# A change to a kernel

A Trainium2 kernel in raw Bass. Each change is traced through the code before it is run; then its result is given, and at the end why.

## The inputs

From the reference program:

~~~python
kernel_name = 'mk_adj_resnorm_d4_adj_r2_2b3fbe'
~~~

The reference program's inputs, by name, type and shape:

~~~text
x: float32 [2048, 128]
adj: float32 [2048, 2048]
L0_gnn_gat_W: float32 [3, 128, 128]
L0_gnn_gat_a: float32 [3, 256, 1]
L0_gnn_edge_Wih: float32 [384, 128]
L0_gnn_edge_Whh: float32 [384, 128]
L0_gnn_edge_bih: float32 [384]
L0_gnn_edge_bhh: float32 [384]
L0_gnn_node_Wih: float32 [384, 128]
L0_gnn_node_Whh: float32 [384, 128]
L0_gnn_node_bih: float32 [384]
L0_gnn_node_bhh: float32 [384]
L1_gnn_neigh_W: float32 [128, 128]
L1_gnn_lin_W: float32 [128, 256]
L2_gnn_weight: float32 [128, 128]
L2_gnn_a_l: float32 [128]
L2_gnn_a_r: float32 [128]
L2_gnn_b: float32 [128]
L3_gnn_gcn_w: float32 [128, 128]
L3_gnn_gcn_b: float32 [128]
L3_gnn_ln_g: float32 [128]
L3_gnn_ln_b: float32 [128]
L3_gnn_w_in: float32 [128, 512]
L3_gnn_conv_w: float32 [256, 4]
L3_gnn_conv_b: float32 [256]
L3_gnn_w_xp: float32 [256, 40]
L3_gnn_w_dt: float32 [8, 256]
L3_gnn_b_dt: float32 [256]
L3_gnn_A_log: float32 [256, 16]
L3_gnn_D_skip: float32 [256]
L3_gnn_w_out: float32 [256, 128]
~~~

## The kernel

This version passes the check below. Parts that the changes do not touch are left out, as marked.

~~~python
from contextlib import ExitStack
import numpy as np
import concourse.bass as bass
from concourse import mybir
ALU = mybir.AluOpType
ACT = mybir.ActivationFunctionType
AXL = mybir.AxisListType
F32 = mybir.dt.float32
BF16 = mybir.dt.bfloat16
I32 = mybir.dt.int32
P = 128
N = 2048
NT = N // P
CH = 512
NCH = N // CH
HEADS = 3
ROWS = 1 + 2 * 3 * HEADS
MASKED = 9.0e15
DI = 2
STATES = 16
DTR = 8
TAPS = 4
PAD = 4
# ... lines 24 to 30 left out
BIGW = QT0 + 4 * CH
# ... lines 32 to 38 left out
def gnn_program(nc, t, out):
    ctx = ExitStack()
    with ctx:
        ctx.enter_context(nc.allow_non_contiguous_dma(reason="small weight vectors, laid out once"))
        def sb(name, shape, dt=F32):
            return ctx.enter_context(nc.sbuf_tensor(name, shape, dt))
        def sem(name):
            return ctx.enter_context(nc.semaphore(name))
        big = sb("big", [P, BIGW])
        PS = ctx.enter_context(nc.psum_tensor("PS", [P, 8, CH], F32))
        at_dram = nc.dram_tensor("at_dram", (N, N), F32, kind="Internal").ap()
        e_dram = nc.dram_tensor("e_dram", (6, N), F32, kind="Internal").ap()
        b_dram = nc.dram_tensor("b_dram", (NCH, STATES, CH), F32, kind="Internal").ap()
        ns = sb("ns", [P, N])
        es = sb("es", [P, N])
        wt = sb("wt", [P, 15, P])
# ... lines 55 to 73 left out
        mv = sb("mv", [P, NT, 2])
        rstd = sb("rstd", [P, NT])
# ... lines 76 to 90 left out
        def region(at, words):
            return big[:, at:at + words]
        X = region(X0, N).rearrange("p (t f) -> p t f", f=P)
        XT = region(XT0, N)
        AT = region(0, NT * N).rearrange("p (t i) -> p t i", i=N)
        SC = region(SC0, 4 * N)
# ... lines 97 to 135 left out
        var_ready, std_ready, x_ready = sem("var_ready"), sem("std_ready"), sem("x_ready")
# ... lines 137 to 150 left out
        a_mm, a_ev, g_mm, g_ev, h_ready, ht_mm, ht_ev = (sem("a_mm"), sem("a_ev"), sem("g_mm"), sem("g_ev"), sem("h_ready"),
                                                         sem("ht_mm"), sem("ht_ev"))
        conv_mm, u_ready, zp_mm, zg_ready = sem("conv_mm"), sem("u_ready"), sem("zp_mm"), sem("zg_ready")
        dbc_mm, dbc_ev, piece_ev, sub_mm = sem("dbc_mm"), sem("dbc_ev"), sem("piece_ev"), sem("sub_mm")
        dt_mm, sp_abs, sp_exp, sp_ln, dt_ready, du_ready = (sem("dt_mm"), sem("sp_abs"), sem("sp_exp"), sem("sp_ln"),
                                                            sem("dt_ready"), sem("du_ready"))
        b_out, b_in = sem("b_out"), [sem("b_in0"), sem("b_in1")]
        da_ready, dbu_ready, scan_done, state_saved = sem("da_ready"), sem("dbu_ready"), sem("scan_done"), sem("state_saved")
        c_mm, cc_ready, hcd_ready, hcp_ready = sem("c_mm"), sem("cc_ready"), sem("hcd_ready"), sem("hcp_ready")
        h_var, h_log, h_root, o_var, o_log, o_root = (sem("h_var"), sem("h_log"), sem("h_root"), sem("o_var"), sem("o_log"),
                                                      sem("o_root"))
        skip_mm, y_mm, y_done, yg_ready, o_mm, o_added = (sem("skip_mm"), sem("y_mm"), sem("y_done"), sem("yg_ready"),
                                                          sem("o_mm"), sem("o_added"))
        block = ctx.enter_context(nc.Block())
        def transpose_into(bank, col, src):
            return nc.tensor.transpose(PS[:, bank, col:col + P], src, ident[:])
        H1, AHT = SC[:, 0:N], SC[:, N:2 * N]
# ... lines 168 to 172 left out
        w_out, gcn_b, ones_row = wt[:, 7:9, :], wt[0:1, 9, :], wt[0:1, 10, :]
        def strip(c, j, n=1):
            return AT[:, j:j + n, c * CH:(c + 1) * CH]
        sc_pairs = [SC[:, k * 2 * CH:(k + 1) * 2 * CH].rearrange("p (b t) -> p b t", b=DI) for k in range(8)]
        hs, hc, dbu = sc_pairs[0:3], sc_pairs[3:5], sc_pairs[5:8]
        cwb = SC[:, 14 * CH:16 * CH].rearrange("p (d k) -> p d k", k=TAPS)
        ahg, cc = XT[:, 0:CH], XT[:, CH:2 * CH]
        hcp = XT[:, 2 * CH:4 * CH].rearrange("p (b t) -> p b t", b=DI)
        u = ns[:, 0:2 * CH].rearrange("p (b t) -> p b t", b=DI)
        wconv = ns[:, 2 * CH:4 * CH].rearrange("p (k d) -> p k d", k=TAPS)
        hT = es
        bb = [strip(0, 0, 4), strip(0, 4, 4)]
        zg, dt_, du = [strip(0, 8, 2), strip(1, 0, 2)], [strip(0, 10, 2), strip(1, 2, 2)], [strip(0, 12, 2), strip(1, 4, 2)]
        pieces = [region(14 * N + CH // 2 * s, CH // 2).bitcast(BF16) for s in range(2)]
        dbc = region(15 * N, CH)
        xo = [strip(1, 6 + c)[:, 0, :].rearrange("p (s f) -> p s f", f=P) for c in range(NCH)]
        ag_tiles = ahg.rearrange("p (s f) -> p s f", f=P)
# ... lines 190 to 192 left out
        STEPS = STATES * NCH
        POOLS = (1, 4, 6)
        def on_pool(k):
            return k % 8 in POOLS and k < STEPS - 3
        def pool_before(k):
            return sum(on_pool(i) for i in range(k))
        def dve_before(k):
            return k - pool_before(k)
        xtiles = X.rearrange("p t f -> p (t f)")
        SPLIT = 1536
        def act_copy(o, i, **kw):
            return nc.scalar.activation(o, i, ACT.Copy, **kw)
        def later_loads(sp):
            sp.dma_start(dgt[:], t["L2_gnn_weight"]).then_inc(w2_in, 16)
            sp.wait_ge(gru_out, 10)
            sp.dma_start(b2b, t["L2_gnn_b"].partition_broadcast(P)).then_inc(b2_in, 16)
            sp.dma_start(gcn_w, t["L3_gnn_gcn_w"]).then_inc(w3_in, 16)
            sp.dma_start(w_in, t["L3_gnn_w_in"].rearrange("k (b m) -> k b m", m=P)).then_inc(w3_in, 16)
# ... lines 211 to 220 left out
            sp.dma_start(w_dt[96 + DTR:97 + DTR, :], t["L3_gnn_b_dt"].rearrange("(o f) -> o f", o=1)).then_inc(w4_in, 16)
            sp.wait_ge(x_ready, 12)
            sp.dma_start(cwb, t["L3_gnn_conv_w"].partition_broadcast(P)).then_inc(cw_in, 16)
            out_tiles = out.rearrange("(t p) f -> p t f", p=P)
            def store(c):
                sp.wait_ge(x_ready, 12 + c + 1 if c < NCH - 1 else 12 + NCH + 1)
                sp.dma_start(out_tiles[:, 4 * c:4 * c + 4, :], xo[c]).then_inc(out_sem, 16)
            for c in range(NCH):
                sp.wait_ge(dbc_ev, c + 1)
                sp.dma_start(b_dram[c], dbc[0:STATES, :]).then_inc(b_out, 16)
                sp.wait_ge(b_out, 16 * (c + 1))
                for r in range(4):
                    group = 4 * c + r
                    if group >= 2:
                        sp.wait_ge(dbu_ready, 4 * group - 4)
                    sp.dma_start(bb[group % 2], b_dram[c, 4 * r:4 * r + 4, :].partition_broadcast(P)).then_inc(b_in[group % 2], 16)
                    if r == 2 and c:
                        store(c - 1)
            store(NCH - 1)
            sp.wait_ge(out_sem, 64)
        def later_pool(pool):
            nc.gpsimd.memset(sel[:], 0.0).then_inc(sel_ready, 1)
            nc.gpsimd.memset(neg[:], 0.0).then_inc(neg_ready, 1)
            for p in range(3):
                pool.wait_ge(sel_ready, p + 1)
                nc.gpsimd.affine_select(out=sel[:], in_=sel[:], compare_op=ALU.not_equal, fill=1.0,
                                        base=-(32 * p + STATES), pattern=[[-1, STATES], [0, P]],
# ... lines 248 to 267 left out
            def make_du(c):
                pool.wait_ge(dt_ready, 2 * c + 2)
                pool.wait_ge(u_ready, 2 * c + 2)
                if c >= 2:
                    pool.wait_ge(dbu_ready, STATES * (c - 1))
                nc.gpsimd.tensor_tensor(du[c % 2], dt_[c % 2], u, ALU.mult).then_inc(du_ready, 1)
            def make_dbu(k):
                c, n = k // STATES, k % STATES
                group = k // 4
                if n == 0:
                    pool.wait_ge(du_ready, c + 1)
                if k % 4 == 0:
                    pool.wait_ge(b_in[group % 2], 16 * (group // 2 + 1))
                if k == 2:
                    pool.wait_ge(wconv_ready, 1)
                if k >= 3:
                    pool.wait_ge(scan_done, 2 * (k - 2))
                nc.gpsimd.tensor_tensor(dbu[k % 3], du[c % 2], bb[group % 2][:, k % 4, :].unsqueeze(1).to_broadcast([P, DI, CH]),
                                        ALU.mult).then_inc(dbu_ready, 1)
            def weigh(k):
                pool.wait_ge(scan_done, 2 * (k + 1))
                pool.wait_ge(cc_ready, pool_before(k + 1))
                if pool_before(k):
                    before = max(i for i in range(k) if on_pool(i))
                    pool.wait_ge(y_mm, before + 1)
                nc.gpsimd.tensor_tensor(hcp, cc.unsqueeze(1).to_broadcast([P, DI, CH]), hs[k % 3],
                                        ALU.mult).then_inc(hcp_ready, 1)
            make_du(0)
            for k in range(3):
# ... lines 297 to 304 left out
        def later_act(act):
# ... lines 306 to 309 left out
            def xt_copy(r, q, bank):
                act.wait_ge(xt_mm, 4 * r + q + 1)
                act_copy(XT[:, q * CH:(q + 1) * CH], PS[:, bank, :]).then_inc(xt_ev, 1)
            def evac(mm, count, dst, q, bank, done):
                act.wait_ge(mm, count)
                act_copy(dst[:, q * CH:(q + 1) * CH], PS[:, bank, :]).then_inc(done, 1)
# ... lines 316 to 380 left out
            for q in range(4):
                root(2, q)
            def a_copy(c, bank):
                act.wait_ge(a_mm, c + 1)
                if c:
                    act.wait_ge(ht_mm, c)
                act_copy(ahg, PS[:, bank, :]).then_inc(a_ev, 1)
            def relu(c, bank):
                act.wait_ge(g_mm, c + 1)
                nc.scalar.activation(ahg, PS[:, bank, :], ACT.Relu).then_inc(g_ev, 1)
            def inverse_root(ready, count, first, tiles, step, done):
                act.wait_ge(ready, count)
                cols = slice(first, first + tiles)
                nc.scalar.activation(rstd[:, cols], mv[:, cols, 1], ACT.Ln, bias=cst[:, 0:1]).then_inc(step, 1)
                act.wait_ge(step, count)
                nc.scalar.activation(rstd[:, cols], rstd[:, cols], ACT.Exp, scale=-0.5).then_inc(done, 1)
            def ht_copy(c, bank):
                act.wait_ge(ht_mm, c + 1)
                nc.scalar.activation(hT[:, c * CH:(c + 1) * CH], PS[:, bank, :], ACT.Identity, scale=ln_g[:],
                                     bias=ln_b[:]).then_inc(ht_ev, 1)
            def u_out(c, b, bank):
                act.wait_ge(conv_mm, 2 * c + b + 1)
                if c:
                    act.wait_ge(du_ready, c)
                    act.wait_ge(skip_mm, c)
                nc.scalar.activation(u[:, b, :], PS[:, bank, :], ACT.Silu, bias=conv_b[:, b:b + 1]).then_inc(u_ready, 1)
            def z_out(c, b, bank):
                act.wait_ge(zp_mm, 2 * c + b + 1)
                if c >= 2:
                    act.wait_ge(o_mm, c - 1)
                nc.scalar.activation(zg[c % 2][:, b, :], PS[:, bank, :], ACT.Silu).then_inc(zg_ready, 1)
            def dbc_copy(c, bank):
                act.wait_ge(dbc_mm, c + 1)
                act.wait_ge(ones_in_dbc, 1)
                if c:
                    act.wait_ge(b_out, 16 * c)
                    act.wait_ge(dt_mm, 2 * c)
                act_copy(dbc[0:104, :], PS[0:104, bank, :]).then_inc(dbc_ev, 1)
            def piece(c, p, bank):
                if p:
                    act.wait_ge(sub_mm, 2 * c + p)
                elif c >= 2:
                    act.wait_ge(c_mm, STATES * (c - 1))
                act_copy(pieces[c % 2][0:96, :], PS[0:96, bank, :]).then_inc(piece_ev, 1)
            def dt_abs(c, b, bank):
                act.wait_ge(dt_mm, 2 * c + b + 1)
                if c >= 2:
                    act.wait_ge(du_ready, c - 1)
                nc.scalar.activation(dt_[c % 2][:, b, :], PS[:, bank, :], ACT.Abs).then_inc(sp_abs, 1)
            def dt_log(c, b):
                act.wait_ge(sp_abs, 2 * c + b + 1)
                v = dt_[c % 2][:, b, :]
                nc.scalar.activation(v, v, ACT.Exp, scale=-1.0).then_inc(sp_exp, 1)
                act.wait_ge(sp_exp, 2 * c + b + 1)
                nc.scalar.activation(v, v, ACT.Ln, bias=1.0).then_inc(sp_ln, 1)
            def exp_and_log():
                nc.scalar.preload_act_table_set("natural_log_exp_and_others")
            def decay(j):
                k, b = j // 2, j % 2
                c, n = k // STATES, k % STATES
                if n == 0:
                    act.wait_ge(dt_ready, 2 * c + b + 1)
                if j >= 3:
                    act.wait_ge(scan_done, j - 2)
                nc.scalar.activation(PS[:, 5 + j % 3, :], dt_[c % 2][:, b, :], ACT.Exp,
                                     scale=na[:, b, n:n + 1]).then_inc(da_ready, 1)
            def c_copy(k):
                act.wait_ge(c_mm, k + 1)
                act.wait_ge(hcp_ready, pool_before(k))
                act_copy(cc, PS[:, 4, :]).then_inc(cc_ready, 1)
            def save_state(k):
                act.wait_ge(scan_done, 2 * (k + 1))
                act_copy(state[:, k % STATES, :], hs[k % 3][:, :, CH - 1]).then_inc(state_saved, 1)
            a_copy(0, 0)
            relu(0, 2)
            act.wait_ge(h_var, 1)
            nc.scalar.activation(rstd[:, 0:4], mv[:, 0:4, 1], ACT.Sqrt, bias=cst[:, 0:1]).then_inc(h_root, 1)
            act.sem_inc(h_log, 1)
            ht_copy(0, 3)
# ... lines 460 to 470 left out
                dt_log(0, b)
            piece(0, 2, 4)
            a_copy(1, 1)
            def prepare(c, n):
                if n == 0:
                    relu(c, 0)
                elif n == 1:
                    inverse_root(h_var, c + 1, 4 * c, 4, h_log, h_root)
                elif n == 2:
                    ht_copy(c, 0)
                elif n == 5:
                    u_out(c, 0, 0)
                elif n == 6:
                    u_out(c, 1, 1)
                elif n == 7:
                    for b in range(DI):
                        z_out(c, b, b)
                    exp_and_log()
                elif n == 8:
                    dbc_copy(c, 0)
                    piece(c, 0, 0)
                elif n == 9:
                    dt_abs(c, 0, 1)
                    piece(c, 1, 0)
                    dt_log(c, 0)
                elif n == 10:
                    piece(c, 2, 0)
                elif n == 11:
                    dt_abs(c, 1, 0)
                    dt_log(c, 1)
                elif n == 15 and c + 1 < NCH:
                    a_copy(c + 1, 1)
            for j in range(3):
                decay(j)
            for k in range(STEPS):
                c, n = k // STATES, k % STATES
                for j in (2 * k + 3, 2 * k + 4):
                    if j < 2 * STEPS:
                        decay(j)
                if on_pool(k):
                    c_copy(k)
                if c < NCH - 1:
                    save_state(k)
                    prepare(c + 1, n)
                if c and n == 2:
                    inverse_root(o_var, c, 4 * (c - 1), 4, o_log, o_root)
            for half in range(2):
                inverse_root(o_var, NCH + half, 4 * (NCH - 1) + 2 * half, 2, o_log, o_root)
        def later_pe(pe):
            def xt_fill(r, q, bank, src):
                for b in range(4):
                    m = transpose_into(bank, b * P, src[:, 4 * q + b, :])
                m.then_inc(xt_mm, 1)
# ... lines 524 to 559 left out
            def x_transpose(q):
                pe.wait_ge(x_ready, q + 1)
                xt_fill(1, q, 4 + q, X)
            def features(q):
                pe.wait_ge(xt_ev, 4 + q + 1)
                tiles_product(q, 4 + q, XT, wt[:, 12, :], l1_h)
# ... lines 566 to 633 left out
            def a_part(c, bank, first, last):
                for jt in range(first, last):
                    m = nc.tensor.matmul(PS[:, bank, :], X[:, jt, :], AT[:, jt, c * CH:(c + 1) * CH], start=(jt == 0),
                                         stop=(jt == NT - 1))
                if last == NT:
                    m.then_inc(a_mm, 1)
            def gcn(c, bank):
                pe.wait_ge(a_ev, c + 1)
                nc.tensor.matmul(PS[:, bank, :], ones_row, gcn_b.unsqueeze(1).to_broadcast([1, 4, P]), start=True, stop=False)
                for s in range(4):
                    m = nc.tensor.matmul(PS[:, bank, s * P:(s + 1) * P], ahg[:, s * P:(s + 1) * P], gcn_w, start=False,
                                         stop=(s == 3))
                m.then_inc(g_mm, 1)
            def h_fill(c, bank):
                pe.wait_ge(h_ready, c + 1)
                for s in range(4):
                    m = transpose_into(bank, s * P, ag_tiles[:, s, :])
                m.then_inc(ht_mm, 1)
            def conv_part(c, b, bank, shifts):
                pe.wait_ge(ht_ev, c + 1)
                for s in shifts:
                    skip = s if c == 0 else 0
                    m = nc.tensor.matmul(PS[:, bank, skip:CH], wconv[:, TAPS - 1 - s, b * P:(b + 1) * P],
                                         hT[:, c * CH + skip - s:(c + 1) * CH - s], start=(s == 0), stop=(s == TAPS - 1))
                if shifts[-1] == TAPS - 1:
                    m.then_inc(conv_mm, 1)
            def z_product(c, b, bank):
                nc.tensor.matmul(PS[:, bank, :], w_in[:, 2 + b, :], hT[:, c * CH:(c + 1) * CH], start=True,
                                 stop=True).then_inc(zp_mm, 1)
            def dbc_product(c, bank):
                pe.wait_ge(u_ready, 2 * c + 2)
                for b in range(DI):
                    m = nc.tensor.matmul(PS[0:104, bank, :], xps[:, b, :], u[:, b, :], start=(b == 0), stop=(b == 1))
                m.then_inc(dbc_mm, 1)
            def take_off(c, p, bank):
                pe.wait_ge(piece_ev, 3 * c + p + 1)
                nc.tensor.matmul(PS[0:96, bank, :], neg[64 * p:96, :], pieces[c % 2][64 * p:96, :], start=False, stop=True,
                                 skip_group_check=True).then_inc(sub_mm, 1)
            def dt_product(c, b, bank):
                pe.wait_ge(dbc_ev, c + 1)
                nc.tensor.matmul(PS[:, bank, :], w_dt[96:97 + DTR, b * P:(b + 1) * P], dbc[96:97 + DTR, :], start=True,
                                 stop=True).then_inc(dt_mm, 1)
            def out_product(c, bank, half, done):
                for s in half:
                    for b in range(DI):
                        m = nc.tensor.matmul(PS[:, bank, s * P:(s + 1) * P], zg[c % 2][:, b, s * P:(s + 1) * P], w_out[:, b, :],
                                             start=(b == 0), stop=(b == 1))
                m.then_inc(done, 1)
            def spread(k):
                c = k // STATES
                if k % STATES == 0:
                    pe.wait_ge(piece_ev, 3 * (c + 1))
                if k:
                    if on_pool(k - 1):
                        pe.wait_ge(cc_ready, pool_before(k))
                    else:
                        pe.wait_ge(hcd_ready, dve_before(k))
                nc.tensor.matmul(PS[:, 4, :], sel[:, k % STATES, :], pieces[c % 2][0:96, :], start=True,
                                 stop=True).then_inc(c_mm, 1)
            def add_up(k):
                c, n = k // STATES, k % STATES
                if n == 0:
                    if c:
                        pe.wait_ge(y_done, c)
                    for b in range(DI):
                        m = nc.tensor.matmul(PS[:, 2 + b, :], dg[:, b, :], u[:, b, :], start=True, stop=False)
                    m.then_inc(skip_mm, 1)
                if on_pool(k):
                    pe.wait_ge(hcp_ready, pool_before(k + 1))
                    v = hcp
                else:
                    pe.wait_ge(hcd_ready, dve_before(k + 1))
                    v = hc[dve_before(k) % 2]
                for b in range(DI):
                    m = nc.tensor.matmul(PS[:, 2 + b, :], ident[:], v[:, b, :], start=False, stop=(n == STATES - 1))
                m.then_inc(y_mm, 1)
            for q in range(4):
                pe.wait_ge(x_ready, 8 + q + 1)
                a_part(0, 0, 4 * q, 4 * q + 4)
            pe.wait_ge(w3_in, 16 * 9)
# ... lines 714 to 731 left out
            a_part(1, 1, 8, 9)
            take_off(0, 1, 4)
            a_part(1, 1, 9, NT)
            pe.wait_ge(sel_ready, 4)
            pe.wait_ge(zg_ready, 2)
            pe.wait_ge(dg_ready, 1)
            def prepare(c, n):
                if n == 0:
                    gcn(c, 0)
                elif n == 2:
                    h_fill(c, 0)
                elif n == 3:
                    conv_part(c, 0, 0, range(0, 2))
                elif n == 4:
                    conv_part(c, 0, 0, range(2, 4))
                elif n == 5:
                    if c >= 2:
                        pe.wait_ge(o_added, c - 1)
                    conv_part(c, 1, 1, range(0, 2))
                elif n == 6:
                    conv_part(c, 1, 1, range(2, 4))
                    pe.wait_ge(u_ready, 2 * c + 1)
                    z_product(c, 0, 0)
                elif n == 7:
                    pe.wait_ge(u_ready, 2 * c + 2)
                    z_product(c, 1, 1)
                elif n == 8:
                    pe.wait_ge(zg_ready, 2 * c + 1)
                    dbc_product(c, 0)
                elif n == 9:
                    pe.wait_ge(zg_ready, 2 * c + 2)
                    dt_product(c, 0, 1)
                    take_off(c, 0, 0)
                elif n == 10:
                    take_off(c, 1, 0)
                elif n == 11:
                    pe.wait_ge(piece_ev, 3 * (c + 1))
                    dt_product(c, 1, 0)
                if 11 <= n and c + 1 < NCH:
                    if n == 11:
                        pe.wait_ge(dt_ready, 2 * c + 1)
                    cuts = (0, 3, 6, 9, 13, 16)
                    a_part(c + 1, 1, cuts[n - 11], cuts[n - 10])
            for k in range(STEPS):
                c, n = k // STATES, k % STATES
                spread(k)
                if k:
                    add_up(k - 1)
                if c < NCH - 1:
                    prepare(c + 1, n)
                if c and n == 1:
                    pe.wait_ge(yg_ready, c)
                    if c < NCH - 1:
                        pe.wait_ge(a_ev, c + 2)
                    out_product(c - 1, 1, range(4), o_mm)
            add_up(STEPS - 1)
            for half in range(2):
                pe.wait_ge(yg_ready, NCH + half)
                out_product(NCH - 1, half, range(2 * half, 2 * half + 2), o_mm)
        def later_dve(dve, link):
            def norm(k, v, ready, residual):
                def scale(q):
                    dve.wait_ge(std_ready, 4 * k + q + 1)
# ... lines 795 to 817 left out
            def add_bank(q):
                return nc.vector.tensor_tensor(xtiles[:, q * CH:(q + 1) * CH], PS[:, 4 + q, :],
                                               xtiles[:, q * CH:(q + 1) * CH], ALU.add)
# ... lines 821 to 912 left out
            nc.vector.tensor_copy(xps[:, :, 96:104], w_xp[:, :, 0:DTR]).then_inc(xps_ready, 1)
            dve.wait_ge(a_mm, 1)
            nc.vector.memset(dbc[96:97 + DTR], 1.0).then_inc(ones_in_dbc, 1)
            def spread_of(v, first, count, done):
                for i in range(count):
                    m = nc.vector.bn_stats(stats[:, first + i, :], v[:, i, :])
                link(m)
                for i in range(count):
                    m = nc.vector.bn_aggr(mv[:, first + i, :], stats[:, first + i, :])
                m.then_inc(done, 1)
            def rescale(v, first, count, ready):
                for i in range(count):
                    m = nc.vector.tensor_scalar(v[:, i, :], v[:, i, :], mv[:, first + i, 0:1], rstd[:, first + i:first + i + 1],
                                                ALU.subtract, ALU.mult)
                m.then_inc(ready, 1)
            def h_spread(c):
                dve.wait_ge(g_ev, c + 1)
                spread_of(ag_tiles, 4 * c, 4, h_var)
            def h_rescale(c):
                dve.wait_ge(h_root, c + 1)
                rescale(ag_tiles, 4 * c, 4, h_ready)
            def softplus(c, b, bank):
                dve.wait_ge(sp_ln, 2 * c + b + 1)
                v = dt_[c % 2][:, b, :]
                nc.vector.scalar_tensor_tensor(v, PS[:, bank, :], 0.0, v, ALU.max, ALU.add).then_inc(dt_ready, 1)
            def scan(k):
                c, n = k // STATES, k % STATES
                dve.wait_ge(dbu_ready, k + 1)
                if k >= 3:
                    dve.wait_ge(state_saved, min(k - 2, STEPS - STATES))
                    if on_pool(k - 3):
                        dve.wait_ge(hcp_ready, pool_before(k - 2))
                    else:
                        dve.wait_ge(hcd_ready, dve_before(k - 2))
                if c:
                    dve.wait_ge(state_saved, k - STATES + 1)
                for b in range(DI):
                    j = 2 * k + b
                    dve.wait_ge(da_ready, j + 1)
                    nc.vector.tensor_tensor_scan(hs[k % 3][:, b, :], PS[:, 5 + j % 3, :], dbu[k % 3][:, b, :],
                                                 state[:, n, b:b + 1] if c else 0.0, ALU.mult, ALU.add).then_inc(scan_done, 1)
            def weigh(k):
                dve.wait_ge(scan_done, 2 * (k + 1))
                dve.wait_ge(c_mm, k + 1)
                own = dve_before(k)
                if own >= 2:
                    before = [i for i in range(k) if not on_pool(i)][-2]
                    dve.wait_ge(y_mm, before + 1)
                nc.vector.tensor_tensor(hc[own % 2], PS[:, 4, :].unsqueeze(1).to_broadcast([P, DI, CH]), hs[k % 3],
                                        ALU.mult).then_inc(hcd_ready, 1)
            def gated(c, cols, done):
                nc.vector.tensor_tensor(zg[c % 2][:, :, cols], PS[:, 2:4, cols], zg[c % 2][:, :, cols], ALU.mult).then_inc(done, 1)
            def residual(c, bank, first, count, done):
                tile = 4 * c + first
                link(nc.vector.tensor_tensor(xo[c][:, first:first + count, :],
                                             PS[:, bank, first * P:(first + count) * P].rearrange("p (s f) -> p s f", f=P),
                                             X[:, tile:tile + count, :], ALU.add))
            h_spread(0)
            dve.wait_ge(h_root, 1)
            link(nc.vector.reciprocal(rstd[:, 0:4], rstd[:, 0:4]))
            rescale(ag_tiles, 0, 4, h_ready)
            for b in range(DI):
                softplus(0, b, 6 + b)
            scan(0)
            for k in range(STEPS):
                c, n = k // STATES, k % STATES
                if k + 1 < STEPS:
                    scan(k + 1)
                if not on_pool(k):
                    weigh(k)
                if c < NCH - 1:
                    if n == 1:
                        h_spread(c + 1)
                    elif n == 2:
                        h_rescale(c + 1)
                    elif n == 10:
                        softplus(c + 1, 0, 1)
                    elif n == 12:
                        softplus(c + 1, 1, 0)
                if c:
                    if n == 0:
                        dve.wait_ge(y_mm, STATES * c)
                        dve.wait_ge(zg_ready, 2 * c)
                        nc.vector.tensor_tensor(zg[(c - 1) % 2], PS[:, 2:4, :], zg[(c - 1) % 2], ALU.mult).then_inc(yg_ready, 1)
                        dve.wait_ge(yg_ready, c)
                        dve.sem_inc(y_done, 1)
                    elif n == 2:
                        dve.wait_ge(o_mm, c)
                        tile = 4 * (c - 1)
                        nc.vector.tensor_tensor(xo[c - 1], PS[:, 1, :].rearrange("p (s f) -> p s f", f=P), X[:, tile:tile + 4, :],
                                                ALU.add).then_inc(o_added, 1)
                        dve.wait_ge(o_added, c)
                        spread_of(xo[c - 1], tile, 4, o_var)
                    elif n == 3:
                        dve.wait_ge(o_root, c)
                        rescale(xo[c - 1], 4 * (c - 1), 4, x_ready)
            last = NCH - 1
            dve.wait_ge(y_mm, STEPS)
            for half in range(2):
                gated(last, slice(half * CH // 2, (half + 1) * CH // 2), yg_ready)
            for half in range(2):
                dve.wait_ge(o_mm, last + half + 1)
                residual(last, half, 2 * half, 2, o_added)
                spread_of(xo[last][:, 2 * half:2 * half + 2, :], 4 * last + 2 * half, 2, o_var)
            for half in range(2):
                dve.wait_ge(o_root, last + half + 1)
                rescale(xo[last][:, 2 * half:2 * half + 2, :], 4 * last + 2 * half, 2, x_ready)
        @block.sync
        def _(sp):
            sp.dma_start(X, x_tiles).then_inc(x_in, 16)
# ... lines 1023 to 1063 left out
        def _(pool):
            nc.gpsimd.memset(ident[:], 0.0).then_inc(ident_ready, 1)
            nc.gpsimd.memset(cst[:, 0:1], 1e-5).then_inc(ident_ready, 1)
            nc.gpsimd.memset(cst[:, 1:2], 1.0).then_inc(ident_ready, 1)
            nc.gpsimd.memset(smask[:, 0], 0.0).then_inc(ident_ready, 1)
            nc.gpsimd.memset(smask[:, 1], 1.0).then_inc(ident_ready, 1)
            pool.wait_ge(ident_ready, 5)
            nc.gpsimd.affine_select(out=ident[:], in_=ident[:], compare_op=ALU.not_equal, fill=1.0, base=0,
                                    pattern=[[-1, P]], channel_multiplier=1).then_inc(ident_ready, 1)
            nc.gpsimd.memset(comb[0:ROWS], 0.0).then_inc(comb_ready, 1)
            for p in range(3):
                pool.wait_ge(comb_ready, p + 1)
                nc.gpsimd.affine_select(out=comb[0:ROWS], in_=comb[0:ROWS], compare_op=ALU.not_equal, fill=-1.0,
                                        base=-(1 + 3 * p), pattern=[[-9, 2], [-1, 3]],
                                        channel_multiplier=1).then_inc(comb_ready, 1)
            later_pool(pool)
# ... lines 1080 to 1291 left out
            def link(ins):
                count[0] += 1
                ins.then_inc(dch, 1)
                dve.wait_ge(dch, count[0])
# ... lines 1296 to 1446 left out
_INS = ["x", "adj", "L0_gnn_gat_W", "L0_gnn_gat_a", "L0_gnn_edge_Wih", "L0_gnn_edge_Whh", "L0_gnn_edge_bih",
# ... lines 1448 to 1451 left out
def kernel(**inputs):
# ... lines 1453 to 1458 left out
    for name in _INS:
        a = _np.ascontiguousarray(inputs[name])
        arrays[f"in_{name}"] = a
        aps[name] = nc.dram_tensor(f"in_{name}", a.shape, _mybir.dt.from_np(a.dtype), kind="ExternalInput").ap()
    out = nc.dram_tensor("out_x", (N, P), F32, kind="ExternalOutput").ap()
# ... lines 1464 to 1467 left out
~~~

## The check

Each version is built for the chip and then run in the instruction-level simulator with its race detector on. The run must end, and the outputs must be finite and agree with the reference within bounds. A version can fail by a data race, a semaphore race, a deadlock, NaN or inf, wrong values, a read of memory that it has not written, or a refusal by the build. The simulator fills memory that was never written with NaN and refuses most reads of bytes that still belong to an earlier tile.

## Change 1, to the kernel above

~~~diff
--- before.py
+++ after.py
@@ -48,7 +48,7 @@
         PS = ctx.enter_context(nc.psum_tensor("PS", [P, 8, CH], F32))
         at_dram = nc.dram_tensor("at_dram", (N, N), F32, kind="Internal").ap()
         e_dram = nc.dram_tensor("e_dram", (6, N), F32, kind="Internal").ap()
-        b_dram = nc.dram_tensor("b_dram", (NCH, STATES, CH), F32, kind="Internal").ap()
+        b_dram = nc.dram_tensor("b_dram", (NCH, 2 * STATES, CH), F32, kind="Internal").ap()
         ns = sb("ns", [P, N])
         es = sb("es", [P, N])
         wt = sb("wt", [P, 15, P])
@@ -155,8 +155,9 @@
         dt_mm, sp_abs, sp_exp, sp_ln, dt_ready, du_ready = (sem("dt_mm"), sem("sp_abs"), sem("sp_exp"), sem("sp_ln"),
                                                             sem("dt_ready"), sem("du_ready"))
         b_out, b_in = sem("b_out"), [sem("b_in0"), sem("b_in1")]
+        c_in = [sem("c_in%d" % r) for r in range(4)]
         da_ready, dbu_ready, scan_done, state_saved = sem("da_ready"), sem("dbu_ready"), sem("scan_done"), sem("state_saved")
-        c_mm, cc_ready, hcd_ready, hcp_ready = sem("c_mm"), sem("cc_ready"), sem("hcd_ready"), sem("hcp_ready")
+        c_mm, hcd_ready, hcp_ready = sem("c_mm"), sem("hcd_ready"), sem("hcp_ready")
         h_var, h_log, h_root, o_var, o_log, o_root = (sem("h_var"), sem("h_log"), sem("h_root"), sem("o_var"), sem("o_log"),
                                                       sem("o_root"))
         skip_mm, y_mm, y_done, yg_ready, o_mm, o_added = (sem("skip_mm"), sem("y_mm"), sem("y_done"), sem("yg_ready"),
@@ -176,8 +177,9 @@
         sc_pairs = [SC[:, k * 2 * CH:(k + 1) * 2 * CH].rearrange("p (b t) -> p b t", b=DI) for k in range(8)]
         hs, hc, dbu = sc_pairs[0:3], sc_pairs[3:5], sc_pairs[5:8]
         cwb = SC[:, 14 * CH:16 * CH].rearrange("p (d k) -> p d k", k=TAPS)
-        ahg, cc = XT[:, 0:CH], XT[:, CH:2 * CH]
-        hcp = XT[:, 2 * CH:4 * CH].rearrange("p (b t) -> p b t", b=DI)
+        ahg = XT[:, 0:CH]
+        hcp = [XT[:, 2 * CH:4 * CH].rearrange("p (b t) -> p b t", b=DI), strip(1, 14, 2)]
+        cc = [strip(1, 10 + r)[:, 0, :] for r in range(4)]
         u = ns[:, 0:2 * CH].rearrange("p (b t) -> p b t", b=DI)
         wconv = ns[:, 2 * CH:4 * CH].rearrange("p (k d) -> p k d", k=TAPS)
         hT = es
@@ -198,6 +200,11 @@
             return sum(on_pool(i) for i in range(k))
         def dve_before(k):
             return k - pool_before(k)
+        def sums_at(k):
+            return [i for i in (k - 2, k - 1) if 0 <= i < STEPS and on_pool(i) == (i == k - 2)]
+        sum_order = [i for k in range(STEPS + 2) for i in sums_at(k)]
+        def sums_with(k):
+            return sum_order.index(k) + 1
         xtiles = X.rearrange("p t f -> p (t f)")
         SPLIT = 1536
         def act_copy(o, i, **kw):
@@ -227,13 +234,21 @@
                 sp.dma_start(out_tiles[:, 4 * c:4 * c + 4, :], xo[c]).then_inc(out_sem, 16)
             for c in range(NCH):
                 sp.wait_ge(dbc_ev, c + 1)
-                sp.dma_start(b_dram[c], dbc[0:STATES, :]).then_inc(b_out, 16)
+                sp.dma_start(b_dram[c], dbc[0:2 * STATES, :]).then_inc(b_out, 16)
                 sp.wait_ge(b_out, 16 * (c + 1))
+                if c == 0:
+                    sp.wait_ge(a_mm, 2)
                 for r in range(4):
                     group = 4 * c + r
                     if group >= 2:
                         sp.wait_ge(dbu_ready, 4 * group - 4)
                     sp.dma_start(bb[group % 2], b_dram[c, 4 * r:4 * r + 4, :].partition_broadcast(P)).then_inc(b_in[group % 2], 16)
+                    for k in range(4 * group, 4 * group + 4):
+                        if on_pool(k):
+                            p, row = pool_before(k), STATES + k % STATES
+                            if p >= 4:
+                                sp.wait_ge(hcp_ready, p - 3)
+                            sp.dma_start(cc[p % 4], b_dram[c, row].partition_broadcast(P)).then_inc(c_in[p % 4], 16)
                     if r == 2 and c:
                         store(c - 1)
             store(NCH - 1)
@@ -285,12 +300,13 @@
                 nc.gpsimd.tensor_tensor(dbu[k % 3], du[c % 2], bb[group % 2][:, k % 4, :].unsqueeze(1).to_broadcast([P, DI, CH]),
                                         ALU.mult).then_inc(dbu_ready, 1)
             def weigh(k):
+                p = pool_before(k)
                 pool.wait_ge(scan_done, 2 * (k + 1))
-                pool.wait_ge(cc_ready, pool_before(k + 1))
-                if pool_before(k):
-                    before = max(i for i in range(k) if on_pool(i))
-                    pool.wait_ge(y_mm, before + 1)
-                nc.gpsimd.tensor_tensor(hcp, cc.unsqueeze(1).to_broadcast([P, DI, CH]), hs[k % 3],
+                pool.wait_ge(c_in[p % 4], 16 * (p // 4 + 1))
+                if p >= 2:
+                    earlier = [i for i in range(k) if on_pool(i)][p - 2]
+                    pool.wait_ge(y_mm, sums_with(earlier))
+                nc.gpsimd.tensor_tensor(hcp[p % 2], cc[p % 4].unsqueeze(1).to_broadcast([P, DI, CH]), hs[k % 3],
                                         ALU.mult).then_inc(hcp_ready, 1)
             make_du(0)
             for k in range(3):
@@ -387,7 +403,7 @@
                 act_copy(ahg, PS[:, bank, :]).then_inc(a_ev, 1)
             def relu(c, bank):
                 act.wait_ge(g_mm, c + 1)
-                nc.scalar.activation(ahg, PS[:, bank, :], ACT.Relu).then_inc(g_ev, 1)
+                nc.scalar.activation(PS[:, bank, :], PS[:, bank, :], ACT.Relu).then_inc(g_ev, 1)
             def inverse_root(ready, count, first, tiles, step, done):
                 act.wait_ge(ready, count)
                 cols = slice(first, first + tiles)
@@ -420,7 +436,7 @@
                 if p:
                     act.wait_ge(sub_mm, 2 * c + p)
                 elif c >= 2:
-                    act.wait_ge(c_mm, STATES * (c - 1))
+                    act.wait_ge(c_mm, dve_before(STATES * (c - 1)))
                 act_copy(pieces[c % 2][0:96, :], PS[0:96, bank, :]).then_inc(piece_ev, 1)
             def dt_abs(c, b, bank):
                 act.wait_ge(dt_mm, 2 * c + b + 1)
@@ -444,10 +460,6 @@
                     act.wait_ge(scan_done, j - 2)
                 nc.scalar.activation(PS[:, 5 + j % 3, :], dt_[c % 2][:, b, :], ACT.Exp,
                                      scale=na[:, b, n:n + 1]).then_inc(da_ready, 1)
-            def c_copy(k):
-                act.wait_ge(c_mm, k + 1)
-                act.wait_ge(hcp_ready, pool_before(k))
-                act_copy(cc, PS[:, 4, :]).then_inc(cc_ready, 1)
             def save_state(k):
                 act.wait_ge(scan_done, 2 * (k + 1))
                 act_copy(state[:, k % STATES, :], hs[k % 3][:, :, CH - 1]).then_inc(state_saved, 1)
@@ -471,48 +483,45 @@
                 dt_log(0, b)
             piece(0, 2, 4)
             a_copy(1, 1)
-            def prepare(c, n):
+            for j in range(3):
+                decay(j)
+            relu(1, 1)
+            def next_chunk(c, n):
                 if n == 0:
-                    relu(c, 0)
-                elif n == 1:
                     inverse_root(h_var, c + 1, 4 * c, 4, h_log, h_root)
                 elif n == 2:
-                    ht_copy(c, 0)
-                elif n == 5:
-                    u_out(c, 0, 0)
-                elif n == 6:
-                    u_out(c, 1, 1)
+                    ht_copy(c, 1)
+                elif n == 4 or n == 6:
+                    u_out(c, n // 2 - 2, 0)
+                    exp_and_log()
                 elif n == 7:
-                    for b in range(DI):
-                        z_out(c, b, b)
-                    exp_and_log()
-                elif n == 8:
                     dbc_copy(c, 0)
                     piece(c, 0, 0)
-                elif n == 9:
-                    dt_abs(c, 0, 1)
-                    piece(c, 1, 0)
-                    dt_log(c, 0)
-                elif n == 10:
-                    piece(c, 2, 0)
-                elif n == 11:
-                    dt_abs(c, 1, 0)
-                    dt_log(c, 1)
-                elif n == 15 and c + 1 < NCH:
-                    a_copy(c + 1, 1)
-            for j in range(3):
-                decay(j)
+                elif n == 8 or n == 9:
+                    piece(c, n - 7, 0)
+                elif n == 10 or n == 12:
+                    dt_abs(c, n // 2 - 5, 0)
+                    dt_log(c, n // 2 - 5)
+                elif n >= 14:
+                    z_out(c, n - 14, 0)
+                    exp_and_log()
+            def chunk_after(c, n):
+                if n == 14:
+                    a_copy(c, 1)
+                elif n == 15:
+                    relu(c, 1)
             for k in range(STEPS):
                 c, n = k // STATES, k % STATES
                 for j in (2 * k + 3, 2 * k + 4):
                     if j < 2 * STEPS:
                         decay(j)
-                if on_pool(k):
-                    c_copy(k)
                 if c < NCH - 1:
                     save_state(k)
-                    prepare(c + 1, n)
-                if c and n == 2:
+                if c < NCH - 2:
+                    chunk_after(c + 2, n)
+                if c < NCH - 1:
+                    next_chunk(c + 1, n)
+                if c and n == 4:
                     inverse_root(o_var, c, 4 * (c - 1), 4, o_log, o_root)
             for half in range(2):
                 inverse_root(o_var, NCH + half, 4 * (NCH - 1) + 2 * half, 2, o_log, o_root)
@@ -680,14 +689,11 @@
                                              start=(b == 0), stop=(b == 1))
                 m.then_inc(done, 1)
             def spread(k):
-                c = k // STATES
+                c, d = k // STATES, dve_before(k)
                 if k % STATES == 0:
                     pe.wait_ge(piece_ev, 3 * (c + 1))
-                if k:
-                    if on_pool(k - 1):
-                        pe.wait_ge(cc_ready, pool_before(k))
-                    else:
-                        pe.wait_ge(hcd_ready, dve_before(k))
+                if d:
+                    pe.wait_ge(hcd_ready, d)
                 nc.tensor.matmul(PS[:, 4, :], sel[:, k % STATES, :], pieces[c % 2][0:96, :], start=True,
                                  stop=True).then_inc(c_mm, 1)
             def add_up(k):
@@ -700,7 +706,7 @@
                     m.then_inc(skip_mm, 1)
                 if on_pool(k):
                     pe.wait_ge(hcp_ready, pool_before(k + 1))
-                    v = hcp
+                    v = hcp[pool_before(k) % 2]
                 else:
                     pe.wait_ge(hcd_ready, dve_before(k + 1))
                     v = hc[dve_before(k) % 2]
@@ -732,58 +738,64 @@
             a_part(1, 1, 8, 9)
             take_off(0, 1, 4)
             a_part(1, 1, 9, NT)
+            gcn(1, 1)
             pe.wait_ge(sel_ready, 4)
             pe.wait_ge(zg_ready, 2)
             pe.wait_ge(dg_ready, 1)
-            def prepare(c, n):
-                if n == 0:
-                    gcn(c, 0)
+            def next_chunk(c, n):
+                if n == 1:
+                    h_fill(c, 1)
                 elif n == 2:
-                    h_fill(c, 0)
+                    pe.wait_ge(zg_ready, 2 * c)
+                    conv_part(c, 0, 0, range(0, 1))
                 elif n == 3:
-                    conv_part(c, 0, 0, range(0, 2))
+                    conv_part(c, 0, 0, range(1, 4))
                 elif n == 4:
-                    conv_part(c, 0, 0, range(2, 4))
+                    pe.wait_ge(u_ready, 2 * c + 1)
+                    conv_part(c, 1, 0, range(0, 2))
                 elif n == 5:
-                    if c >= 2:
-                        pe.wait_ge(o_added, c - 1)
-                    conv_part(c, 1, 1, range(0, 2))
+                    conv_part(c, 1, 0, range(2, 4))
                 elif n == 6:
-                    conv_part(c, 1, 1, range(2, 4))
-                    pe.wait_ge(u_ready, 2 * c + 1)
+                    dbc_product(c, 0)
+                elif n == 7 or n == 8:
+                    take_off(c, n - 7, 0)
+                elif n == 9:
+                    pe.wait_ge(piece_ev, 3 * (c + 1))
+                    dt_product(c, 0, 0)
+                elif n == 11:
+                    pe.wait_ge(dt_ready, 2 * c + 1)
+                    dt_product(c, 1, 0)
+                elif n == 13:
+                    pe.wait_ge(dt_ready, 2 * c + 2)
                     z_product(c, 0, 0)
-                elif n == 7:
-                    pe.wait_ge(u_ready, 2 * c + 2)
-                    z_product(c, 1, 1)
-                elif n == 8:
+                elif n == 14:
                     pe.wait_ge(zg_ready, 2 * c + 1)
-                    dbc_product(c, 0)
-                elif n == 9:
-                    pe.wait_ge(zg_ready, 2 * c + 2)
-                    dt_product(c, 0, 1)
-                    take_off(c, 0, 0)
-                elif n == 10:
-                    take_off(c, 1, 0)
-                elif n == 11:
-                    pe.wait_ge(piece_ev, 3 * (c + 1))
-                    dt_product(c, 1, 0)
-                if 11 <= n and c + 1 < NCH:
-                    if n == 11:
-                        pe.wait_ge(dt_ready, 2 * c + 1)
-                    cuts = (0, 3, 6, 9, 13, 16)
-                    a_part(c + 1, 1, cuts[n - 11], cuts[n - 10])
+                    z_product(c, 1, 0)
+            cuts = {4: (0, 1), 7: (1, 3), 8: (3, 5), 9: (5, 7), 10: (7, 9), 11: (9, 11), 12: (11, 14), 13: (14, 16)}
+            def chunk_after(c, n):
+                if n == 4:
+                    if c >= 3:
+                        pe.wait_ge(o_added, c - 2)
+                    pe.wait_ge(ht_ev, c)
+                if n in cuts:
+                    a_part(c, 1, *cuts[n])
+                elif n == 14:
+                    gcn(c, 1)
             for k in range(STEPS):
                 c, n = k // STATES, k % STATES
-                spread(k)
-                if k:
-                    add_up(k - 1)
-                if c < NCH - 1:
-                    prepare(c + 1, n)
-                if c and n == 1:
+                if not on_pool(k):
+                    spread(k)
+                for i in sums_at(k):
+                    add_up(i)
+                if c and n == 2:
                     pe.wait_ge(yg_ready, c)
                     if c < NCH - 1:
-                        pe.wait_ge(a_ev, c + 2)
+                        pe.wait_ge(ht_ev, c + 2)
                     out_product(c - 1, 1, range(4), o_mm)
+                if c < NCH - 1:
+                    next_chunk(c + 1, n)
+                if c < NCH - 2:
+                    chunk_after(c + 2, n)
             add_up(STEPS - 1)
             for half in range(2):
                 pe.wait_ge(yg_ready, NCH + half)
@@ -920,17 +932,19 @@
                 for i in range(count):
                     m = nc.vector.bn_aggr(mv[:, first + i, :], stats[:, first + i, :])
                 m.then_inc(done, 1)
-            def rescale(v, first, count, ready):
+            def rescale(v, src, first, count, ready):
                 for i in range(count):
-                    m = nc.vector.tensor_scalar(v[:, i, :], v[:, i, :], mv[:, first + i, 0:1], rstd[:, first + i:first + i + 1],
+                    m = nc.vector.tensor_scalar(v[:, i, :], src[:, i, :], mv[:, first + i, 0:1], rstd[:, first + i:first + i + 1],
                                                 ALU.subtract, ALU.mult)
                 m.then_inc(ready, 1)
-            def h_spread(c):
+            def bank_tiles(bank):
+                return PS[:, bank, :].rearrange("p (s f) -> p s f", f=P)
+            def h_spread(c, bank):
                 dve.wait_ge(g_ev, c + 1)
-                spread_of(ag_tiles, 4 * c, 4, h_var)
-            def h_rescale(c):
+                spread_of(bank_tiles(bank), 4 * c, 4, h_var)
+            def h_rescale(c, bank):
                 dve.wait_ge(h_root, c + 1)
-                rescale(ag_tiles, 4 * c, 4, h_ready)
+                rescale(ag_tiles, bank_tiles(bank), 4 * c, 4, h_ready)
             def softplus(c, b, bank):
                 dve.wait_ge(sp_ln, 2 * c + b + 1)
                 v = dt_[c % 2][:, b, :]
@@ -953,11 +967,11 @@
                                                  state[:, n, b:b + 1] if c else 0.0, ALU.mult, ALU.add).then_inc(scan_done, 1)
             def weigh(k):
                 dve.wait_ge(scan_done, 2 * (k + 1))
-                dve.wait_ge(c_mm, k + 1)
+                dve.wait_ge(c_mm, dve_before(k + 1))
                 own = dve_before(k)
                 if own >= 2:
-                    before = [i for i in range(k) if not on_pool(i)][-2]
-                    dve.wait_ge(y_mm, before + 1)
+                    earlier = [i for i in range(k) if not on_pool(i)][-2]
+                    dve.wait_ge(y_mm, sums_with(earlier))
                 nc.vector.tensor_tensor(hc[own % 2], PS[:, 4, :].unsqueeze(1).to_broadcast([P, DI, CH]), hs[k % 3],
                                         ALU.mult).then_inc(hcd_ready, 1)
             def gated(c, cols, done):
@@ -967,45 +981,42 @@
                 link(nc.vector.tensor_tensor(xo[c][:, first:first + count, :],
                                              PS[:, bank, first * P:(first + count) * P].rearrange("p (s f) -> p s f", f=P),
                                              X[:, tile:tile + count, :], ALU.add))
-            h_spread(0)
+            h_spread(0, 2)
             dve.wait_ge(h_root, 1)
             link(nc.vector.reciprocal(rstd[:, 0:4], rstd[:, 0:4]))
-            rescale(ag_tiles, 0, 4, h_ready)
+            h_rescale(0, 2)
             for b in range(DI):
                 softplus(0, b, 6 + b)
             scan(0)
+            h_spread(1, 1)
             for k in range(STEPS):
                 c, n = k // STATES, k % STATES
                 if k + 1 < STEPS:
                     scan(k + 1)
                 if not on_pool(k):
                     weigh(k)
+                if c and n == 0:
+                    dve.wait_ge(y_mm, STATES * c)
+                    dve.wait_ge(zg_ready, 2 * c)
+                    nc.vector.tensor_tensor(zg[(c - 1) % 2], PS[:, 2:4, :], zg[(c - 1) % 2], ALU.mult).then_inc(yg_ready, 1)
+                    dve.wait_ge(yg_ready, c)
+                    dve.sem_inc(y_done, 1)
+                if c and n == 3:
+                    dve.wait_ge(o_mm, c)
+                    tile = 4 * (c - 1)
+                    nc.vector.tensor_tensor(xo[c - 1], bank_tiles(1), X[:, tile:tile + 4, :], ALU.add).then_inc(o_added, 1)
+                    dve.wait_ge(o_added, c)
+                    spread_of(xo[c - 1], tile, 4, o_var)
+                if c and n == 4:
+                    dve.wait_ge(o_root, c)
+                    rescale(xo[c - 1], xo[c - 1], 4 * (c - 1), 4, x_ready)
                 if c < NCH - 1:
-                    if n == 1:
-                        h_spread(c + 1)
-                    elif n == 2:
-                        h_rescale(c + 1)
-                    elif n == 10:
-                        softplus(c + 1, 0, 1)
-                    elif n == 12:
-                        softplus(c + 1, 1, 0)
-                if c:
                     if n == 0:
-                        dve.wait_ge(y_mm, STATES * c)
-                        dve.wait_ge(zg_ready, 2 * c)
-                        nc.vector.tensor_tensor(zg[(c - 1) % 2], PS[:, 2:4, :], zg[(c - 1) % 2], ALU.mult).then_inc(yg_ready, 1)
-                        dve.wait_ge(yg_ready, c)
-                        dve.sem_inc(y_done, 1)
-                    elif n == 2:
-                        dve.wait_ge(o_mm, c)
-                        tile = 4 * (c - 1)
-                        nc.vector.tensor_tensor(xo[c - 1], PS[:, 1, :].rearrange("p (s f) -> p s f", f=P), X[:, tile:tile + 4, :],
-                                                ALU.add).then_inc(o_added, 1)
-                        dve.wait_ge(o_added, c)
-                        spread_of(xo[c - 1], tile, 4, o_var)
-                    elif n == 3:
-                        dve.wait_ge(o_root, c)
-                        rescale(xo[c - 1], 4 * (c - 1), 4, x_ready)
+                        h_rescale(c + 1, 1)
+                    elif n == 10 or n == 12:
+                        softplus(c + 1, n // 2 - 5, 0)
+                if c < NCH - 2 and n == 15:
+                    h_spread(c + 2, 1)
             last = NCH - 1
             dve.wait_ge(y_mm, STEPS)
             for half in range(2):
@@ -1016,7 +1027,8 @@
                 spread_of(xo[last][:, 2 * half:2 * half + 2, :], 4 * last + 2 * half, 2, o_var)
             for half in range(2):
                 dve.wait_ge(o_root, last + half + 1)
-                rescale(xo[last][:, 2 * half:2 * half + 2, :], 4 * last + 2 * half, 2, x_ready)
+                part = xo[last][:, 2 * half:2 * half + 2, :]
+                rescale(part, part, 4 * last + 2 * half, 2, x_ready)
         @block.sync
         def _(sp):
             sp.dma_start(X, x_tiles).then_inc(x_in, 16)
~~~

### Trace

1. Hunks in order.
   - `b_dram` doubles to 32 rows per chunk.
   - `c_in[0..3]` are added and `cc_ready` goes.
   - `hcp` becomes two buffers (XT columns 1024-2047 and `strip(1, 14, 2)`). `cc` becomes `strip(1, 10..13)`.
   - `sums_at`, `sum_order` and `sums_with` are new.
   - SP stores 32 rows, waits `a_mm` 2, and loads C rows into `cc`.
   - Pool `weigh` waits on `c_in` and `y_mm`.
   - `relu` writes PSUM in place. `piece` gets a new `c_mm` count. `c_copy` goes.
   - The ACT, PE and DVE schedules are rearranged over banks 0 and 1. `rescale` gains `src`.

2. Sum order. `on_pool` holds for k = 1, 4, 6, 9, 12, 14, and so on up to 60. `sums_at` gives k=1: 0; k=2: none; k=3: 1, 2; k=4: 3; k=5: none; k=6: 4, 5; k=8: 6, 7; k=16: 14, 15; k=17: 16; k=62: 60, 61; k=63: 62; and the tail adds 63. Every step appears once and in ascending order, so `sums_with(k)` is k+1. The flags stay right: n=0 starts through the skip matmul and n=15 stops.

3. Are the new strips free? `AT` rows in column strip 1 hold `zg[1]` 0-1, `dt_[1]` 2-3, `du[1]` 4-5, `xo` 6-9, `cc` 10-13 and `hcp[1]` 14-15, which are disjoint. The last reader is `a_part(1, ...)`, all 16 rows. SP waits `a_mm` 2 before any `cc` load. The first write of `hcp[1]` (p=1) follows `c_in[1]`, hence also `a_mm` 2. Later `a_part` calls read columns from 1024 up.

4. C loads. Row `STATES + k % STATES` of `b_dram[c]` comes from dbc rows 16-31, the rows that `sel` picks with base `-(32*p + STATES)`. `dbc_copy` copies them before any `take_off`, in full fp32. Slot reuse: p=4 (k=12) waits `hcp_ready` 1, the reader of p=0, and p=8 waits 5. The next DMA on a `c_in` slot starts only after Pool has passed the earlier wait, so two never share a count. Waits are 16, 16, 16, 16, 32, and so on.

5. Could SP stall itself? In group 5, p=7 and 8 (k=20, 22) wait `hcp_ready` 4 and 5, meaning k=9 and 12, long behind. Group 6 then loads B for k=24. The `store(0)` wait is on DVE k=20, whose scan(21) needs only group 5. No cycle arises. The left-out part of Pool's main loop is not guessed at.

6. Bank 4. PE spreads only Vector steps. `spread(k)` waits `hcd_ready` at `dve_before(k)`, so all earlier readers are done. DVE waits `c_mm` at `dve_before(k+1)`, k's own spread. `piece(2, 0)` waits `c_mm` 10, which is exactly the ten spreads of chunk 0. This agrees.

7. `hcp` and `hc` reuse. Pool p=5 (k=14) uses slot 1, last used by p=3 (k=9), and waits `y_mm` 10. DVE k=7 waits for step 3, `y_mm` 4. Both sums are issued earlier on PE.

8. Prologue. `relu(0, 2)` leaves bank 2 live until `h_rescale(0, 2)`; `h_fill(0, ...)` waits `h_ready` 1. PE lines 714-731 are left out, so whether bank 2 is touched earlier is not visible. `gcn(1, 1)` waits `a_ev` 2, after ACT has read bank 1. ACT's `a_copy(1, 1)` follows `piece(0, 2, 4)`, whose `take_off` is already issued. `relu(1, 1)` waits `g_mm` 2, and DVE `h_spread(1, 1)` waits `g_ev` 2 after scan(0), whose decays ACT issues before that relu. The decays overwrite banks 5-7 after `dt_ready` 1 and 2.

9. Bank 1, middle trip.
   - PE k=1: `h_fill(1, 1)` waits `h_ready` 2, after DVE's last bank read.
   - PE k=4: `a_part(2)` waits `ht_ev` 2.
   - k=13 finishes jt 14-15; the cuts cover 0 to 16 without a gap.
   - ACT k=14 copies with `ht_mm` 2. PE k=14 runs `gcn(2, 1)` on `a_ev` 3. ACT k=15 relu, then DVE k=15 statistics.
   - DVE k=16 rescales and PE k=17 fills.
   - PE k=18: `out_product(0)` waits `ht_ev` 3. DVE reads at k=19.
   - PE k=20: `a_part(3)` waits `o_added` 1.
   - k=34 waits `ht_ev` 4. k=50 is ordered by `yg_ready` 3, which DVE issues after `o_added` 2.

10. Does k=14 lock? PE waits `zg_ready` 3. ACT reaches it after `a_copy(2, 1)`, whose `a_mm` 3 was issued at PE k=13. Then `gcn` waits `a_ev` 3, already given. ACT's relu at k=15 needs only that `gcn`. DVE at k=15 runs scan(16) first, needing decays 32 and 33, which ACT issues before the relu. No cycle.

11. Bank 0.
    - n=2 waits `zg_ready` 2c, then conv 0; `u_out` at n=4. PE waits `u_ready` 2c+1 before conv 1.
    - `dbc_product` waits 2c+2. The pieces alternate through `piece_ev` and `sub_mm`, and nothing else writes bank 0 between, so the accumulation bits survive.
    - `dt_product` 0 waits the third piece. The second waits `dt_ready` 2c+1 (DVE n=10) and z 0 waits 2c+2 (DVE n=12).
    - Those DVE points need spread(10) and scan(13), neither behind the waiting PE instruction.

12. `zg_ready` 8 is waited by nobody. Can the final gating or bank 0's last product overtake `z_out(3, 1, 0)`? ACT issues it at k=47, before decays 99 and later. The Trainium skill's PSUM page calls ScalarE a strict FIFO, and DVE has waited `da_ready` 128 by then. The kernel already lets one increment on the last of a run stand for the earlier ones, as in `rescale`. DVE's `yg_ready` then carries the order to PE. Closed.

13. Save, root and state order. At k=0, ACT waits `h_var` 2 and `h_log` 2, where `sem_inc` supplied the first. DVE `h_rescale(1, 1)` comes after scan(1), whose decays precede the root. At k=20, `o_root` 1 comes after `u_out(2, 0, 0)`, fed by PE k=19. The Silu calls are followed by `exp_and_log()` before the next Exp or Ln.

14. Operands. ACT reads and writes fp32 PSUM; DVE takes one PSUM tensor plus two SBUF pointer scalars; Pool touches only SBUF. The PSUM page allows these. `ahg` is rewritten only after `gcn` has read it (`g_mm`, `g_ev`, `h_root`). Semaphores grow by a net three; the full count is not visible.

15. Weighing. The riskiest new access is the last z write into `zg[1]` and its bank 0 read, closed by `dve.wait_ge(da_ready, j + 1)` on later ACT work. The remaining doubt lies in the left-out prologue and Pool loop. The forecast is a pass.

Verdict before the run: it passes the check (chance of passing: 82 in 100).

### Result

The version passed the check. It also gave the right result on a Trainium2 chip.

## Why change 1 passed

A near version deadlocked:

~~~text
DeadlockException: Deadlock detected!
simulate(): machine quiescent with 46 timeline(s) still parked — deadlock:
  core 0 I-1559: parked on SemWait { wait: SyncWait { sync_type: semaphore, id: 233, ant_name: Some("scan_done"), wait_mode: sem_ge_imm, wait_value: Some(9), wait_reg: None }, receive_overhead_ns: 8 }
  core 0 I-174: parked on SemWait { wait: SyncWait { sync_type: semaphore, id: 232, ant_name: Some("dbu_ready"), wait_mode: sem_ge_imm, wait_value: Some(8), wait_reg: None }, receive_overhead_ns: 0 }
[cut]
~~~

From that version to this one:

~~~diff
--- before.py
+++ after.py
@@ -437,5 +437,5 @@
                     act.wait_ge(sub_mm, 2 * c + p)
                 elif c >= 2:
-                    act.wait_ge(c_mm, STATES * (c - 1))
+                    act.wait_ge(c_mm, dve_before(STATES * (c - 1)))
                 act_copy(pieces[c % 2][0:96, :], PS[0:96, bank, :]).then_inc(piece_ev, 1)
             def dt_abs(c, b, bank):
@@ -968,5 +968,5 @@
             def weigh(k):
                 dve.wait_ge(scan_done, 2 * (k + 1))
-                dve.wait_ge(c_mm, k + 1)
+                dve.wait_ge(c_mm, dve_before(k + 1))
                 own = dve_before(k)
                 if own >= 2:
~~~

The change issues `spread(k)` only for steps that are not on Pool, so `c_mm` now counts Vector steps, and every wait on it had to be recounted.

In the near version `dve.wait_ge(c_mm, k + 1)` at k=2 asks for 3. Only `spread(0)` and `spread(2)` have been issued. The third increment comes from `spread(3)`, which waits `hcd_ready` 2, and that is given by the very `weigh(2)` that is stuck.

The message fits this cycle, though it does not name the pair. DVE has run scans 0 to 3, so `scan_done` stands at 8 and `decay(11)` parks on 9. Pool's step 7 needs `scan_done` 10, so `dbu_ready` cannot pass 7 and SP, before group 3, parks on 8.

`dve_before(k + 1)` asks for 2 at k=2, which `spread(2)` supplies.

The other recounted line would likely have hung later (not run). `piece(2, 0)` would wait `c_mm` 16, which `spread(24)` gives, while PE at k=23 waits in `take_off` for that piece. `dve_before(16)` is 10, the last spread that reads chunk 0's pieces.

The rule comes from the code: a wait must count only increments that can be issued without it.

The trace in hindsight. The forecast was right. Step 6 decided it: it recounted both `c_mm` waits, with `c_mm` 10 for `piece(2, 0)` and k's own spread for `weigh`. It did not follow what the old count would do at k=2, and step 15 named the z write as the riskiest access instead. Step 5 left Pool's main loop open, step 8 the prologue's use of bank 2 and step 14 the semaphore total. These rested on left-out lines, and the simulator's pass settles them for this build and check. The chip run gave the right result on its own account.

To carry over. When a change drops some of the instructions that increment a semaphore, recount every wait on that semaphore from the first dropped step on, and check that the increment it needs does not itself wait on the waiter.
